# A change to a kernel

A Trainium2 kernel in raw Bass. Each change is traced through the code before it is run; then its result is given, and at the end why.

## The inputs

From the reference program:

~~~python
kernel_name = 'mk_audio_tower_d2_tok_aud1d512_r4_7bc3e2'
~~~

The reference program's inputs, by name, type and shape:

~~~text
x: float32 [64, 5000]
L0_tok_weight: float32 [16, 5000, 128]
L0_tok_bias: float32 [16, 128]
L0_tok_mask: float32 [5000, 128]
L0_attn_Wq: float32 [128, 512]
L0_attn_Wkv: float32 [128, 1024]
L0_attn_Wo: float32 [512, 128]
L0_attn_mu: float32 [2, 8, 64]
L0_attn_gamma: float32 [128]
L0_attn_beta: float32 [128]
L0_ffn_gate_w: float32 [64, 128]
L0_ffn_w1: float32 [64, 128, 128]
L0_ffn_w3: float32 [64, 128, 128]
L0_ffn_w2: float32 [64, 128, 128]
L0_ffn_sw1: float32 [128, 352]
L0_ffn_sw3: float32 [128, 352]
L0_ffn_sw2: float32 [352, 128]
L1_attn_ln1_g: float32 [128]
L1_attn_ln1_b: float32 [128]
L1_attn_Wq: float32 [128, 128]
L1_attn_bq: float32 [128]
L1_attn_Wk: float32 [128, 128]
L1_attn_bk: float32 [128]
L1_attn_Wv: float32 [128, 128]
L1_attn_bv: float32 [128]
L1_attn_Wo: float32 [128, 128]
L1_attn_bo: float32 [128]
L1_attn_ln2_g: float32 [128]
L1_attn_ln2_b: float32 [128]
L1_attn_W1: float32 [128, 512]
L1_attn_b1: float32 [512]
L1_attn_W2: float32 [512, 128]
L1_attn_b2: float32 [128]
L1_ffn_gate_w: float32 [8, 128]
L1_ffn_w1: float32 [8, 512, 128]
L1_ffn_w2: float32 [8, 128, 512]
L1_ffn_w3: float32 [8, 512, 128]
L1_ffn_sw1: float32 [512, 128]
L1_ffn_sw2: float32 [128, 512]
~~~

## The kernel

This version passes the check below. Parts that the changes do not touch are left out, as marked.

~~~python
from contextlib import ExitStack
import concourse.bass as bass
from concourse import mybir
F32 = mybir.dt.float32
F32R = mybir.dt.float32r
U32 = mybir.dt.uint32
ALU = mybir.AluOpType
ACT = mybir.ActivationFunctionType
AX = mybir.AxisListType
P = 128
S, B, D = 64, 16, 128
NT = S * B // P
ROWS = S * B
G = 5000
GT = G // P
GR = G - GT * P
NHEAD, DH = 8, 64
NC = NHEAD * DH // P
SCALE = DH ** -0.5
E0, K0 = 64, 8
SLOTS = 4
IS_CHUNKS = 3
H1, DH1 = 8, 16
# ... lines 24 to 29 stand in the diff
RING = 6
FEW = P * 3
def audio_tower(nc, a, out):
    ctx = ExitStack()
    with ctx:
        def sb(name, shape, dt=F32):
            return ctx.enter_context(nc.sbuf_tensor(name, shape, dt))
        def sem(name):
# ... lines 38 to 50 stand in the diff
        mu = sb("mu", [P, 2, NC])
        gate0 = sb("gate0", [P, E0])
# ... lines 53 to 66 left out
        H = sb("H", [P, NT, D])
        Y = sb("Y", [P, NT, D])
        XN = sb("XN", [P, NT, D])
# ... lines 70 to 74 left out
        over = ring[:].rearrange("p j n -> p (j n)")
# ... lines 76 to 85 left out
        LQ = [[sb(f"LQ{u}{n2}", [P, 2, NC, P]) for n2 in range(2)] for u in range(2)]
        RK = [[sb(f"RK{u}{n2}", [P, NC, P]) for n2 in range(2)] for u in range(2)]
        ksq = [sb(f"ksq{u}", [P, NC, P]) for u in range(2)]
        vt = [sb(f"vt{u}", [P, NHEAD * DH]) for u in range(2)]
# ... lines 90 to 96 left out
        XTh = sb("XTh", [P, ROWS], F32R)
        XTl = sb("XTl", [P, ROWS], F32R)
        few = [sb(f"few{u}", [P, FEW]) for u in range(SLOTS)]
        fewh13 = [sb(f"fewh13{u}", [P, 2 * P], F32R) for u in range(2)]
        fewl13 = [sb(f"fewl13{u}", [P, 2 * P], F32R) for u in range(2)]
        fewh2 = [sb(f"fewh2{u}", [P, P], F32R) for u in range(2)]
        fewl2 = [sb(f"fewl2{u}", [P, P], F32R) for u in range(2)]
        comb_b = [over[:, u * ROWS:(u + 1) * ROWS] for u in range(SLOTS)]
        act_s = [sb(f"act_s{u}", [P, 512]) for u in range(2)]
        act_g = [sb(f"act_g{u}", [P, 512]) for u in range(2)]
# ... lines 107 to 116 stand in the diff
        HN2 = HN
        VA = sb("VA", [P, NT, H1, DH1 + 1])
        qbd = [LQ[u][0][:].rearrange("p a c r -> p (a c) r") for u in range(2)]
        am = [LQ[u][1][:].rearrange("p a c r -> p (a c) r") for u in range(2)]
# ... lines 121 to 130 stand in the diff
            (mu[:].rearrange("p c k -> p (c k)"), a["mu_cols"]),
# ... lines 132 to 143 left out
        names = """first_loaded const_loaded tail_loaded tok_masked tok_used tok_done h0_ready fill_done va_filled ones_filled xn_ready
# ... lines 145 to 148 left out
            lmax_sub lexp comb_ready combT_done combT_copied comb_stored ht_done ht_copied
            few_loaded0 few_loaded1 few_loaded2 few_loaded3 row_loaded0 row_loaded1 row_loaded2 row_loaded3 w13h_ready w13l_ready w2h_ready w2l_ready
# ... lines 151 to 162 stand in the diff
        def steps(eng, step):
            def peeled(t):
                step(t, t % 2, lambda d: 0 <= t + d < NT)
            for t in range(-2, 2):
                peeled(t)
            with eng.Fori(1, NT // 2 - 1) as i:
                for u in range(2):
                    step(2 * i + u, u, lambda d: True)
# ... lines 171 to 186 stand in the diff
            return isinstance(w, int) and W1 <= w < W1 + C1
# ... lines 188 to 190 left out
        def _(sp):
# ... lines 192 to 196 left out
            with sp.Fori(1, GT // RING) as r:
                for j in range(RING):
                    sp.wait_ge(s["tok_used"], RING * (r - 1) + j + 1)
                    load_tile(r * RING + j, j)
            for j in range(GT % RING):
                k = GT // RING * RING + j
                sp.wait_ge(s["tok_used"], k - RING + 1)
                load_tile(k, j)
# ... lines 205 to 232 stand in the diff
                sp.dma_start(o[:, 4 * h:4 * h + 4, :], H[:, 4 * h:4 * h + 4, :]).then_inc(s["out_stored"], 16)
            sp.wait_ge(s["out_stored"], 32)
        @block.scalar
# ... lines 236 to 241 stand in the diff
                               ).then_inc(s["h0_ready"], 1)
            def attention(t, u, has):
                v = 1 - u
                if has(1):
                    act.wait_ge(s["k_done"], t + 2)
                    wait(act, "x_done", 2 * t)
                    for n2 in range(2):
                        rows = slice(S * n2, S * n2 + S)
# ... lines 250 to 253 left out
                if has(-1):
                    act.wait_ge(s["pT_done"], t)
                    wait(act, "pv_done", t - 2)
                    nc.scalar.copy(pT[v][:], bank[6][:].rearrange("p (c r) -> p c r", c=NC)).then_inc(s["pT_ready"], 1)
# ... lines 258 to 277 left out
                if has(2):
                    act.wait_ge(s["xT_done"], t + 3)
                    wait(act, "v_done", t + 1)
                    nc.scalar.copy(hT[u][:], bank[0][:, 0:P]).then_inc(s["hT_ready"], 1)
                if has(0):
                    act.wait_ge(s["e_ready"], t + 1)
                    nc.scalar.activation(sc[u][:], sc[u][:], ACT.Exp, scale=-1.0).then_inc(s["p_exp"], 1)
            steps(act, attention)
            def copy_transposed(n, h, b, dst):
                act.wait_ge(s["tr_done"], 2 * n + h + 1)
                src = bank[b][:] if len(dst.shape) == 2 else bank[b][:].rearrange("p (t d) -> p t d", d=D)
                nc.scalar.copy(dst, src).then_inc(s["tr_copied"], 1)
            def XT_half(h):
                return XT[:, 512 * h:512 * h + 512]
            def x_high(n, h):
                act.wait_ge(s["tr_copied"], 2 * n + h + 1)
                nc.scalar.copy(XTh[:, 512 * h:512 * h + 512], XT_half(h)).then_inc(s["xth_ready"], 1)
            def logits_copy(layer, e):
                for h in range(2):
# ... lines 297 to 306 stand in the diff
                wait(act, "h_done", 2 * (w - 1))
                wait(act, "w13l_ready", w - 1)
                nc.scalar.copy(fewh13[u % 2][:], few[u][:, 0:2 * P]).then_inc(s["w13h_ready"], 1)
            def w2_high(w, u):
# ... lines 311 to 321 stand in the diff
            def hidden_high(n, m):
# ... lines 323 to 342 stand in the diff
            x_high(0, 0)
            for h in range(2):
                act.wait_ge(s["ht_done"], h + 1)
                nc.scalar.copy(HT[:, 512 * h:512 * h + 512], bank[2 + h][:]).then_inc(s["ht_copied"], 1)
            w13_high(0, 0, 0)
            copy_transposed(0, 1, 1, XT_half(1))
# ... lines 349 to 356 stand in the diff
                copy_transposed(2, h, h, XT_half(h))
                cols = slice(512 * h, 512 * h + 512)
# ... lines 359 to 377 left out
            w13_high(W1, W1 // SLOTS, W1 % SLOTS)
            for h in range(2):
# ... lines 380 to 386 stand in the diff
            def roots(n, count):
# ... lines 388 to 393 left out
            def attention(t, u, has):
                if has(2):
# ... lines 396 to 399 left out
                    wait(pool, "xT_done", t + 1)
# ... lines 401 to 413 stand in the diff
            chunks(pool, chunk, 0)
            roots(6, 4)
            for T in range(NT):
                pool.wait_ge(s["qk_ready"], 2 * (T // 4) + 1)
                wait(pool, "at_done", 2 * (T - 1))
                pool.tensor_tensor(qbd[T % 2], QT[:, P * T:P * T + P].unsqueeze(1).broadcast_to([P, H1, P]),
                                   headmask[:].unsqueeze(2).broadcast_to([P, H1, P]), ALU.mult
# ... lines 421 to 426 stand in the diff
                base, n = 0, 0
                def __call__(self, ins):
                    self.n += 1
                    ins.then_inc(s["dve_step"], 1)
                def sync(self):
                    dve.wait_ge(s["dve_step"], self.base + self.n)
                def link(self, ins):
                    self(ins)
                    self.sync()
            chain = Chain()
# ... lines 437 to 452 left out
            def normalised(dst, src, h, n, signal=None, count=0):
                dve.wait_ge(s["rstd_ready"], n)
                for T in range(4 * h, 4 * h + 4):
                    ins = dve.tensor_scalar(dst[:, T, :], src[:, T, :], mv[:, T, 0:1], rstd[:, T:T + 1],
                                            ALU.subtract, ALU.mult)
                    if signal and T == 4 * h + 3:
                        ins.then_inc(s[signal], 1)
# ... lines 460 to 462 left out
                if signal:
                    dve.wait_ge(s[signal], count)
            def half(buf, h):
                return buf[:, 4 * h:4 * h + 4, :]
            def vec(n):
                return rowvec[:, n, :].unsqueeze(1).broadcast_to([P, 4, D])
            def mask(rows, slot_ap):
# ... lines 470 to 475 stand in the diff
                    other = slice(S * (1 - n2), S * (1 - n2) + S)
# ... lines 477 to 486 left out
            for h in range(2):
                dve.wait_ge(s["h0_ready"], h + 1)
                n = stats_of(H, h)
# ... lines 490 to 495 stand in the diff
                dve.wait_ge(s["xs_ready"], NT)
                normalised(XN, Y, h, n)
                chain.link(dve.tensor_tensor(half(XN, h), half(XN, h), vec(0), ALU.mult))
                chain.link(dve.tensor_tensor(half(XN, h), half(XN, h), vec(1), ALU.add))
                dve.tensor_tensor(half(H, h), half(H, h), half(XN, h), ALU.add).then_inc(s["hsum_ready"], 1)
# ... lines 501 to 559 left out
            def x_low(layer, h):
                cols = slice(512 * h, 512 * h + 512)
                dve.wait_ge(s["xth_ready"], 2 * layer + h + 1)
# ... lines 563 to 566 left out
            TAKEN = -3.0e38
            def router0_select():
                dve.wait_ge(s["logits_copied"], 2)
# ... lines 570 to 589 stand in the diff
                chain.sync()
                for T in range(NT):
# ... lines 592 to 603 stand in the diff
                                  ).then_inc(s["w13l_ready"], 1)
# ... lines 605 to 608 left out
            def hidden(n, m, gelu):
                dve.wait_ge(s["gated_ready"], n + 1)
                dve.wait_ge(s["h_done"], n + 1)
                wait(dve, "hidh_ready", n - 1)
                wait(dve, "hidl_ready", n - 1)
                if gelu:
                    dve.tensor_copy(hid[m % 2][:], act_g[m % 2][:]).then_inc(s["hid_ready"], 1)
# ... lines 616 to 622 left out
            def chunk(w, i, u, age):
                n = 2 * w
# ... lines 625 to 631 stand in the diff
                hidden(n + 1, 2 * u + 1, is_gelu(w))
                hidden_low(n, 2 * u)
# ... lines 634 to 639 stand in the diff
            x_low(0, 1)
            router0_select()
            chunks(dve, chunk, 0)
            for h in range(2):
                dve.wait_ge(s["ht_copied"], h + 1)
                dve.wait_ge(s["y_done"], 2 * W1 - 1 + h)
# ... lines 646 to 659 left out
                dve.tensor_tensor(half(HN, h), half(HN, h), vec(3), ALU.add).then_inc(s["norm_ready"], 1)
# ... lines 661 to 691 left out
                dve.tensor_tensor(half(HN2, h), half(HN2, h), vec(5), ALU.add).then_inc(s["norm_ready"], 1)
# ... lines 693 to 716 left out
            for h in range(2):
                dve.wait_ge(s["y_done"], 2 * WEND - 1 + h)
                dve.tensor_copy(HT[:, 512 * h:512 * h + 512], bank[4 + h][:]).then_inc(s["g_ready"], 1)
# ... lines 720 to 726 stand in the diff
                return pe.matmul(bank[h][S * b2:S * b2 + S, :], src[:, B * D:B * D + S],
                                 src[:, 1024 * b2 + 512 * h:1024 * b2 + 512 * h + 512], **flags)
            def tile_products(src):
                for h in range(2):
                    for b2 in range(2):
                        mm = tok_product(src, h, b2, start=False, stop=False)
                mm.then_inc(s["tok_used"], 1)
# ... lines 734 to 760 left out
            def attention(t, u, has):
# ... lines 762 to 814 left out
                if has(-1):
                    pe.wait_ge(s["vec0_ready"], t)
                    pe.wait_ge(s["vec1_ready"], t)
                    for c in range(NC):
                        mm = pe.matmul(bank[7][:, 2 * P:3 * P], vecT[v][:, c, :, :].rearrange("p b i -> p (b i)"),
                                       wo[:, c, :], start=(c == 0), stop=(c == NC - 1))
                    mm.then_inc(s["wo_done"], 1)
# ... lines 822 to 824 left out
            def transposed(src_tile, h, b, signal="tr_done"):
                for k in range(4):
                    tr = pe.transpose(bank[b][:, P * k:P * k + P], src_tile(4 * h + k), ident[:])
                tr.then_inc(s[signal], 1)
            def XT_tile(T):
                return XT[:, P * T:P * T + P]
            def logits(gate, e, h):
                for T in range(4 * h, 4 * h + 4):
# ... lines 833 to 842 stand in the diff
            pe.wait_ge(s["norm_ready"], 1)
# ... lines 844 to 847 left out
            pe.wait_ge(s["norm_ready"], 2)
            transposed(lambda T: XN[:, T, :], 1, 1)
# ... lines 850 to 855 stand in the diff
                return pe.matmul(dst, low, x_high, start=False, stop=stop)
            def units_in(w, n, m, u, h):
                cols = slice(512 * h, 512 * h + 512)
                wait(pe, "act_ready", n - 1)
                for j in range(1 if is_gelu(w) else 2):
                    if j == 1:
                        wait(pe, "hid_ready", n - 1)
                    c = slice(P * j, P * j + P)
                    mm = three(bank[2 * j + m % 2][:], fewh13[u % 2][:, c], fewl13[u % 2][:, c], XTh[:, cols], XTl[:, cols],
                               True, True)
                    if is_gelu(w) or j == 1:
                        mm.then_inc(s["h_done"], 1)
                    else:
                        mm.then_inc(s["h1_done"], 1)
# ... lines 870 to 875 left out
            def chunk(w, i, u, age):
                n, m = 2 * w, 2 * u
                pe.wait_ge(s["w13l_ready"], w + 1)
                if age == 0:
                    pe.wait_ge(s["xtl_ready"], 2 if w == 0 else 4)
                units_in(w, n, m, u, 0)
                if age == 2:
                    unit_out(w - 2, n - 3, m - 3, isinstance(w, int) and w in (2, W1 + 2), False)
                units_in(w, n + 1, m + 1, u, 1)
                if age:
                    unit_out(w - 1, n - 2, m - 2, age == 1, False)
                if is_last(w):
                    unit_out(w - 1, n - 1, m - 1, False, False)
# ... lines 889 to 897 stand in the diff
            for h in range(2):
                transposed(XT_tile, h, h)
            def rows_product(h, b, bias, terms, signal):
                pe.matmul(bank[b][:], onesrow[:, 0:P], bvob2[:, bias, :].unsqueeze(1).broadcast_to([1, 4, D]),
                          start=True, stop=True)
                for T in range(4 * h, 4 * h + 4):
                    for left, right in terms(T):
                        mm = pe.matmul(bank[b][:, D * (T % 4):D * (T % 4) + D], left, right, start=False,
                                       stop=True, skip_group_check=True)
                mm.then_inc(s[signal], 1)
            for h in range(2):
                pe.wait_ge(s["norm_ready"], 3 + h)
# ... lines 910 to 967 left out
            for h in range(2):
                pe.wait_ge(s["norm_ready"], 7 + h)
# ... lines 970 to 973 left out
            chunks(pe, chunk, 1)
# ... lines 975 to 980 stand in the diff
    from concourse.bass_utils import run_bass_kernel_spmd as run
# ... lines 982 to 984 left out
    arrays = {"tok_main": tok[:GT * P].reshape(GT, P, TOKW), "tok_tail": tok[GT * P:]}
# ... lines 986 to 988 left out
    arrays["headones"] = (p[:, None] // S == p[None, :] // S).astype(np.float32)
# ... lines 990 to 995 stand in the diff
              "L1_attn_ln1_b", "L1_attn_ln2_g", "L1_attn_ln2_b", "L1_attn_Wq", "L1_attn_Wk", "L1_attn_Wv",
              "L1_attn_Wo", "L1_attn_W1", "L1_attn_W2"):
        arrays[n] = x[n]
    for n in ("L1_attn_bq", "L1_attn_bk"):
        arrays[n] = x[n].reshape(D, 1)
    for n in ("L1_attn_bv", "L1_attn_bo", "L1_attn_b2"):
        arrays[n] = x[n].reshape(1, D)
# ... lines 1003 to 1007 left out
    few0 = np.zeros((IS_CHUNKS + E0, P, 3, P), np.float32)
# ... lines 1009 to 1014 left out
    few0[IS_CHUNKS:, :, 0] = x["L0_ffn_w1"]
# ... lines 1016 to 1027 stand in the diff
    a = {n: nc.dram_tensor(f"in_{n}", v.shape, F32, kind="ExternalInput").ap() for n, v in arrays.items()}
# ... lines 1029 to 1032 left out
~~~

## The check

Each version is built for the chip and then run in the instruction-level simulator with its race detector on. The run must end, and the outputs must be finite and agree with the reference within bounds. A version can fail by a data race, a semaphore race, a deadlock, NaN or inf, wrong values, a read of memory that it has not written, or a refusal by the build. The simulator fills memory that was never written with NaN and refuses most reads of bytes that still belong to an earlier tile. The race detector takes semaphore waits and drains, with what follows from them, as order. Queue order serves between TensorE's matmuls and transposes, except in the row-tile case below; on another engine it does not order a compute instruction's write after an earlier compute instruction's read, whatever the distance. It also counts as data races, when nothing orders them, two engines on one PSUM bank and 32-partition quadrant, reads included; two matmuls from different row tiles of one tiling mode into one bank and quadrant; and two Pool instructions in which different Q7 cores both read or both write the same 16 partitions, the cores being counted from each operand's start partition. A wait on an engine's compute instruction covers its earlier compute instructions. Most reads of SBUF or PSUM bytes last written under another tensor's name are refused, padding included.

## Change 1, to the kernel above

~~~diff
--- before.py
+++ after.py
@@ -24,6 +24,7 @@
 FF = 512
 E1, I1 = 8, 512
 C1 = I1 // P
+MT = (ROWS - E1) // P + E1
 EPS = 1e-5
 DEN_MIN = 1e-6
 TOKW = B * D + S + D
@@ -38,13 +39,19 @@
             return ctx.enter_context(nc.semaphore(name))
         bank = [ctx.enter_context(nc.psum_tensor(f"bank{i}", [P, 512], F32)) for i in range(8)]
         comb_rows0 = nc.dram_tensor("comb_rows0", [E0, ROWS], F32).ap()
-        comb_rows1 = nc.dram_tensor("comb_rows1", [E1 * C1, ROWS], F32).ap()
+        x_grouped = nc.dram_tensor("x_grouped", [MT * P, D], F32).ap()
+        y_grouped = nc.dram_tensor("y_grouped", [MT * P, D], F32).ap()
         ident = sb("ident", [P, P])
         headones = sb("headones", [P, P])
         causal = sb("causal", [P, P])
         headmask = sb("headmask", [P, H1])
         iota8 = sb("iota8", [P, E1])
         onesrow = sb("onesrow", [1, 512])
+        before_p = sb("before_p", [P, P])
+        allones = sb("allones", [P, P])
+        before_e = sb("before_e", [P, E1, E1])
+        steps128 = sb("steps128", [P, MT])
+        row_id = sb("row_id", [P, 1])
         wq = sb("wq", [P, NHEAD * DH])
         wkv = sb("wkv", [P, 2 * NHEAD * DH])
         wo = sb("wo", [P, NC, D])
@@ -107,10 +114,9 @@
         hid = [sb(f"hid{u}", [P, 512]) for u in range(2)]
         hidh = [sb(f"hidh{u}", [P, 512], F32R) for u in range(4)]
         hidl = [sb(f"hidl{u}", [P, 512], F32R) for u in range(4)]
-        lg = sb("lg", [P, NT, E0])
-        lgr = sb("lgr", [P, NT, E0])
-        comb = sb("comb", [P, NT, E0])
-        combT = sb("combT", [E0, ROWS])
+        lg, lgr = (vt[u][:].rearrange("p (t e) -> p t e", e=E0) for u in range(2))
+        comb = ksq[0][:].rearrange("p c r -> p (c r)").rearrange("p (t e) -> p t e", e=E0)
+        combT = LQ[1][0][0:E0, :, :, :].rearrange("p a c r -> p (a c r)")
         mx = sb("mx", [P, NT, 8])
         mxi = sb("mxi", [P, NT, 8], U32)
         rs8 = sb("rs8", [P, NT])
@@ -121,10 +127,40 @@
         den = sb("den", [P, NT, H1])
         rden = sb("rden", [P, NT, H1])
         AO = XN
+        onehot = sb("onehot", [P, NT, E1])
+        rank = sb("rank", [P, NT, E1])
+        counts = sb("counts", [P, E1])
+        cmp8 = sb("cmp8", [P, E1, NT])
+        full = sb("full", [P, E1])
+        base = sb("base", [P, E1])
+        ends = sb("ends", [P, E1])
+        cmp_e = sb("cmp_e", [P, MT, E1])
+        tile_e = sb("tile_e", [P, MT])
+        place = sb("place", [P, NT])
+        place_i = sb("place_i", [P, NT], U32)
+        wrow_i = sb("wrow_i", [P, MT], U32)
+        places = [0]
+        def region(n):
+            places[0] += n
+            return over[:, places[0] - n:places[0]]
+        e13 = [region(2 * I1) for u in range(2)]
+        e2 = [region(C1 * D) for u in range(2)]
+        e13h = [XTh[:], sb("e13h1", [P, 2 * I1], F32R)[:]]
+        e13l = [XTl[:], sb("e13l1", [P, 2 * I1], F32R)[:]]
+        e2h = [hidh[2 + u][:] for u in range(2)]
+        e2l = [hidl[2 + u][:] for u in range(2)]
+        xgh = [fewh2[u][:] for u in range(2)]
+        xgl = [fewl2[u][:] for u in range(2)]
+        assert places[0] <= 10 * ROWS
+        places[0] = 11 * ROWS
+        xg = [region(D) for u in range(2)]
+        yg = [region(D) for u in range(2)]
         bias0, bias1 = (LQ[u][0][0:1, :, :, :].rearrange("p a c r -> p (a c r)") for u in range(2))
         consts = [
             (onesrow[:], a["onesrow"]),
             (bias0, a["tok_bias_row"][:, 0:B * D // 2]), (bias1, a["tok_bias_row"][:, B * D // 2:]),
+            (before_p[:], a["before_p"]), (allones[:], a["allones"]), (steps128[:], a["steps128"]),
+            (before_e[:].rearrange("p e f -> p (e f)"), a["before_e"]), (row_id[:], a["row_id"]),
             (ident[:], a["ident"]), (headones[:], a["headones"]),
             (wq[:], a["L0_attn_Wq"]), (wkv[:], a["L0_attn_Wkv"]),
             (wo[:], a["L0_attn_Wo"].rearrange("(c p) d -> p c d", p=P)),
@@ -151,12 +187,15 @@
             h1_done h_done act_ready gated_ready hid_ready hidh_ready hidl_ready y_done g_ready
             qk1_done erq_ready qk_ready v1_done va_ready qbd_ready at_done am_ready
             num_done ao_ready wo1_done x2_ready ff1_done ft_ready ff2_done
+            onehot_ready rank_done places_ready rows_cleared cleared rows_scattered
+            e13_loaded0 e13_loaded1 e2_loaded0 e2_loaded1 xg_loaded0 xg_loaded1 e13h_ready e13l_ready e2h_ready
+            e2l_ready xgT_done xgh_ready xgl_ready s1_done s3_done silu_ready hs_ready hsT_done hsh_ready hsl_ready
+            yg_done yg_ready yg_stored y_gathered shared_done shared_added
             out_ready out_stored""".split()
         s = {n: sem(n) for n in names}
         tok_loaded = [sem(f"tok_loaded{j}") for j in range(RING)]
         W1 = IS_CHUNKS + E0
-        WEND = W1 + C1 + E1 * C1
-        FIRST_ROUTED = (IS_CHUNKS, W1 + C1)
+        WEND = W1 + C1
         def wait(eng, name, value):
             if not isinstance(value, int) or value > 0:
                 eng.wait_ge(s[name], value)
@@ -171,16 +210,29 @@
             for t in range(NT - 2, NT + 1):
                 peeled(t)
         def chunks(eng, body, layer):
-            first, end = ((0, W1), (W1, WEND))[layer]
-            loop0 = -(-(FIRST_ROUTED[layer] + 1) // SLOTS)
-            loop1 = end // SLOTS
-            for w in range(first, SLOTS * loop0):
-                body(w, w // SLOTS, w % SLOTS, min(w - first, 2))
-            with eng.Fori(loop0, loop1) as i:
+            if layer == 1:
+                for w in range(W1, WEND):
+                    body(w, w // SLOTS, w % SLOTS, min(w - W1, 2))
+                return
+            for w in range(SLOTS):
+                body(w, 0, w, min(w, 2))
+            with eng.Fori(1, W1 // SLOTS) as i:
                 for u in range(SLOTS):
                     body(SLOTS * i + u, i, u, 2)
-            for w in range(SLOTS * loop1, end):
+            for w in range(W1 // SLOTS * SLOTS, W1):
                 body(w, w // SLOTS, w % SLOTS, 2)
+        def routed(eng, step):
+            def peeled(t):
+                step(t, t % 2, lambda d: 0 <= t + d < MT)
+            for t in range(-1, 4):
+                peeled(t)
+            with eng.Fori(2, (MT - 1) // 2) as i:
+                for u in range(2):
+                    step(2 * i + u, u, lambda d: True)
+            for t in range((MT - 1) // 2 * 2, MT + 2):
+                peeled(t)
+        def slot_loads(t, u):
+            return 16 * (t // 2 + 1) if isinstance(t, int) else 8 * (t - u) + 16
         def is_last(w):
             return isinstance(w, int) and w + 1 in (W1, WEND)
         def is_gelu(w):
@@ -205,28 +257,35 @@
             sp.wait_ge(s["tok_used"], GT // RING * RING - RING + GT % RING + 1)
             sp.dma_start(tail, a["tok_tail"]).then_inc(s["tail_loaded"], 16)
             def load_chunk(w, i, u, age, layer):
-                few_dram, rows = (a["few0"], comb_rows0) if layer == 0 else (a["few1"], comb_rows1)
-                base = 0 if layer == 0 else W1
+                few_dram, first = ((a["few0"], 0), (a["few1"], W1))[layer]
                 wait(sp, "w2l_ready", w - 3)
-                sp.dma_start(few[u][:], few_dram[bass.ds(w - base, 1), :, :].rearrange("e p n -> (e p) n")
+                sp.dma_start(few[u][:], few_dram[bass.ds(w - first, 1), :, :].rearrange("e p n -> (e p) n")
                              ).then_inc(s[f"few_loaded{u}"], 16)
+                if layer == 1:
+                    return
                 wait(sp, "gated_ready", 2 * (w - 3))
                 if isinstance(w, int) and w == 0:
                     sp.wait_ge(s["tok_done"], 2)
-                if isinstance(w, int) and w == W1:
-                    sp.wait_ge(s["ff2_done"], 2)
-                if isinstance(w, int) and w < FIRST_ROUTED[layer]:
+                if isinstance(w, int) and w < IS_CHUNKS:
                     row = a["ones_row"].partition_broadcast(P)
                 else:
-                    first = FIRST_ROUTED[layer]
-                    if isinstance(w, int) and w == first:
-                        sp.wait_ge(s["combT_copied"], 2 * layer + 2)
-                        sp.dma_start(rows, combT[0:rows.shape[0], :]).then_inc(s["comb_stored"], 16)
-                        sp.wait_ge(s["comb_stored"], 16 * (layer + 1))
-                    row = rows[bass.ds(w - first, 1), :].rearrange("a n -> (a n)").partition_broadcast(P)
+                    if isinstance(w, int) and w == IS_CHUNKS:
+                        sp.wait_ge(s["combT_copied"], 2)
+                        sp.dma_start(comb_rows0, combT).then_inc(s["comb_stored"], 16)
+                        sp.wait_ge(s["comb_stored"], 16)
+                    row = comb_rows0[bass.ds(w - IS_CHUNKS, 1), :].rearrange("a n -> (a n)").partition_broadcast(P)
                 sp.dma_start(comb_b[u], row).then_inc(s[f"row_loaded{u}"], 16)
             for layer in range(2):
                 chunks(sp, lambda *k: load_chunk(*k, layer), layer)
+            def grouped(t, u, has):
+                if has(1):
+                    wait(sp, "xgT_done", t)
+                    sp.dma_start(xg[1 - u], x_grouped[bass.ds(P * (t + 1), P), :]).then_inc(s[f"xg_loaded{1 - u}"], 16)
+                if has(-2):
+                    sp.wait_ge(s["yg_ready"], t - 1)
+                    sp.dma_start(y_grouped[bass.ds(P * (t - 2), P), :], yg[u]).then_inc(s["yg_stored"], 16)
+            sp.wait_ge(s["rows_scattered"], 16 * NT)
+            routed(sp, grouped)
             o = out.rearrange("(t s) b d -> (s b) t d", s=P // B)
             for h in range(2):
                 sp.wait_ge(s["out_ready"], h + 1)
@@ -236,6 +295,9 @@
         def _(act):
             for n, (dst, src) in enumerate(consts):
                 act.dma_start(dst, src).then_inc(s["first_loaded" if n < N_FIRST else "const_loaded"], 16)
+            act.wait_ge(s["rows_cleared"], 1)
+            act.dma_start(x_grouped.rearrange("(t p) d -> p t d", p=P), Y[:, 0:1, :].broadcast_to([P, MT, D])
+                          ).then_inc(s["cleared"], 16)
             for h in range(2):
                 act.wait_ge(s["tok_done"], h + 1)
                 nc.scalar.copy(H[:, 4 * h:4 * h + 4, :], bank[h][:].rearrange("p (t d) -> p t d", d=D)
@@ -297,10 +359,10 @@
                     act.wait_ge(s["logits_done"], 2 * layer + h + 1)
                     nc.scalar.copy(lg[:, 4 * h:4 * h + 4, 0:e], bank[6 + h][:, 0:4 * e].rearrange(
                         "p (t e) -> p t e", e=e)).then_inc(s["logits_copied"], 1)
-            def comb_transposed(layer, n):
+            def comb_transposed():
                 for h in range(2):
-                    act.wait_ge(s["combT_done"], 2 * layer + h + 1)
-                    nc.scalar.copy(combT[0:n, 512 * h:512 * h + 512], bank[6 + h][0:n, :]
+                    act.wait_ge(s["combT_done"], h + 1)
+                    nc.scalar.copy(combT[:, 512 * h:512 * h + 512], bank[6 + h][0:E0, :]
                                    ).then_inc(s["combT_copied"], 1)
             def w13_high(w, i, u):
                 act.wait_ge(s[f"few_loaded{u}"], 16 * (i + 1))
@@ -311,11 +373,8 @@
                 wait(act, "y_done", 2 * (w - 1))
                 wait(act, "w2l_ready", w - 1)
                 nc.scalar.copy(fewh2[u % 2][:], few[u][:, 2 * P:]).then_inc(s["w2h_ready"], 1)
-            def activate(n, m, gelu, gelu_units):
-                if gelu:
-                    act.wait_ge(s["h_done"], n + 1)
-                else:
-                    act.wait_ge(s["h1_done"], n + 1 - gelu_units)
+            def activate(n, m, gelu):
+                act.wait_ge(s["h_done" if gelu else "h1_done"], n + 1)
                 wait(act, "gated_ready", n - 1)
                 nc.scalar.activation(act_s[m % 2][:], bank[m % 2][:], ACT.Gelu if gelu else ACT.Silu
                                      ).then_inc(s["act_ready"], 1)
@@ -323,20 +382,18 @@
                 act.wait_ge(s["hid_ready"], n + 1)
                 wait(act, "y_done", n - 3)
                 nc.scalar.copy(hidh[m % 4][:], hid[m % 2][:]).then_inc(s["hidh_ready"], 1)
-            def chunk(w, i, u, age, gelu_units):
+            def chunk(w, i, u, age):
                 n = 2 * w
                 if not is_last(w):
                     w13_high(w + 1, i + (u + 1) // SLOTS, (u + 1) % SLOTS)
-                activate(n, 2 * u, is_gelu(w), gelu_units)
+                activate(n, 2 * u, is_gelu(w))
                 if age:
                     hidden_high(n - 1, 2 * u - 1)
-                activate(n + 1, 2 * u + 1, is_gelu(w), gelu_units)
+                activate(n + 1, 2 * u + 1, is_gelu(w))
                 hidden_high(n, 2 * u)
                 w2_high(w, u)
                 if isinstance(w, int) and w == 1:
-                    comb_transposed(0, E0)
-                if isinstance(w, int) and w == W1 + 1:
-                    comb_transposed(1, E1 * C1)
+                    comb_transposed()
                 if is_last(w):
                     hidden_high(n + 1, 2 * u + 1)
             copy_transposed(0, 0, 0, XT_half(0))
@@ -349,8 +406,8 @@
             x_high(0, 1)
             logits_copy(0, E0)
             act.wait_ge(s["lmax_sub"], 1)
-            nc.scalar.activation(comb[:], comb[:], ACT.Exp).then_inc(s["lexp"], 1)
-            chunks(act, lambda *k: chunk(*k, gelu_units=0), 0)
+            nc.scalar.activation(comb, comb, ACT.Exp).then_inc(s["lexp"], 1)
+            chunks(act, chunk, 0)
             for h in range(2):
                 copy_transposed(1, h, h, H[:, 4 * h:4 * h + 4, :])
             for h in range(2):
@@ -380,7 +437,35 @@
                 copy_transposed(5, h, h, XT_half(h))
                 x_high(5, h)
             logits_copy(1, E1)
-            chunks(act, lambda *k: chunk(*k, gelu_units=2 * C1), 1)
+            chunks(act, chunk, 1)
+            def grouped(t, u, has):
+                v = 1 - u
+                if has(-2):
+                    act.wait_ge(s["hsT_done"], t - 1)
+                    wait(act, "yg_done", t - 3)
+                    nc.scalar.copy(hidh[u][:], bank[4][:]).then_inc(s["hsh_ready"], 1)
+                if has(0):
+                    act.wait_ge(s["s1_done"], t + 1)
+                    wait(act, "hs_ready", t - 1)
+                    nc.scalar.activation(act_s[u][:], bank[2 * u][:], ACT.Silu).then_inc(s["silu_ready"], 1)
+                if has(1):
+                    act.wait_ge(s[f"e13_loaded{v}"], slot_loads(t + 1, v))
+                    wait(act, "s3_done", t)
+                    wait(act, "e13l_ready", t)
+                    nc.scalar.copy(e13h[v], e13[v]).then_inc(s["e13h_ready"], 1)
+                if has(-2):
+                    act.wait_ge(s["yg_done"], t - 1)
+                    wait(act, "yg_stored", 16 * (t - 3))
+                    nc.scalar.copy(yg[u], bank[5][:, 0:D]).then_inc(s["yg_ready"], 1)
+                if has(1):
+                    act.wait_ge(s["xgT_done"], t + 2)
+                    nc.scalar.copy(xgh[v], bank[6][:, 0:P]).then_inc(s["xgh_ready"], 1)
+                if has(0):
+                    act.wait_ge(s[f"e2_loaded{u}"], slot_loads(t, u))
+                    wait(act, "yg_done", t - 1)
+                    wait(act, "e2l_ready", t - 1)
+                    nc.scalar.copy(e2h[u], e2[u]).then_inc(s["e2h_ready"], 1)
+            routed(act, grouped)
         @block.gpsimd
         def _(pool):
             pool.memset(neg_half[:], -0.5).then_inc(s["fill_done"], 1)
@@ -401,13 +486,17 @@
                     pool.tensor_copy(xs[u][:], XN[:, bass.ds(t + 2, 1), :].rearrange("p a d -> p (a d)")
                                      ).then_inc(s["xs_ready"], 1)
             def chunk(w, i, u, age):
-                pool.wait_ge(s[f"row_loaded{u}"], 16 * (i + 1))
+                if not is_gelu(w):
+                    pool.wait_ge(s[f"row_loaded{u}"], 16 * (i + 1))
                 for h in range(2):
                     n = 2 * w + h
                     pool.wait_ge(s["act_ready"], n + 1)
                     wait(pool, "hid_ready", n - 1)
-                    pool.tensor_tensor(act_g[h][:], act_s[h][:], comb_b[u][:, 512 * h:512 * h + 512], ALU.mult
-                                       ).then_inc(s["gated_ready"], 1)
+                    if is_gelu(w):
+                        pool.tensor_copy(act_g[h][:], act_s[h][:]).then_inc(s["gated_ready"], 1)
+                    else:
+                        pool.tensor_tensor(act_g[h][:], act_s[h][:], comb_b[u][:, 512 * h:512 * h + 512], ALU.mult
+                                           ).then_inc(s["gated_ready"], 1)
             roots(0, 2)
             steps(pool, attention)
             roots(2, 4)
@@ -421,6 +510,30 @@
                                    ).then_inc(s["qbd_ready"], 1)
             roots(10, 4)
             chunks(pool, chunk, 1)
+            pool.wait_ge(s["places_ready"], 2)
+            pool.wait_ge(s["cleared"], 16)
+            pool.wait_ge(s["norm_ready"], 8)
+            for T in range(NT):
+                pool.indirect_dma_start(x_grouped, bass.IndirectOffsetOnAxis(ap=place_i[:, T:T + 1], axis=0),
+                                        XN[:, T, :], None).then_inc(s["rows_scattered"], 16)
+            def expert_rows(t, dst, src, signal):
+                pool.indirect_dma_start(dst, None, src, bass.IndirectOffsetOnAxis(ap=wrow_i[:, t:t + 1], axis=0)
+                                        ).then_inc(s[signal], 16)
+            for t in range(-1, MT):
+                u, v = t % 2, (t + 1) % 2
+                if t + 1 < MT:
+                    wait(pool, "e13l_ready", t)
+                    expert_rows(t + 1, e13[v], a["expert13"], f"e13_loaded{v}")
+                    wait(pool, "e2l_ready", t)
+                    expert_rows(t + 1, e2[v], a["expert2"], f"e2_loaded{v}")
+                if t >= 0:
+                    pool.wait_ge(s["e2h_ready"], t + 1)
+                    pool.tensor_tensor(e2l[u], e2[u], e2h[u].bitcast(F32), ALU.subtract).then_inc(s["e2l_ready"], 1)
+            pool.wait_ge(s["yg_stored"], 16 * MT)
+            for T in range(NT):
+                pool.indirect_dma_start(Y[:, T, :], None, y_grouped,
+                                        bass.IndirectOffsetOnAxis(ap=place_i[:, T:T + 1], axis=0)
+                                        ).then_inc(s["y_gathered"], 16)
         @block.vector
         def _(dve):
             class Chain:
@@ -470,6 +583,7 @@
                 w = slot_ap[:, 0:B * D].rearrange("p (b d) -> p b d", d=D)
                 m = slot_ap[:, B * D + S:].unsqueeze(1).broadcast_to([rows, B, D])
                 dve.tensor_tensor(w, w, m, ALU.mult).then_inc(s["tok_masked"], 1)
+            dve.memset(Y[:, 0, :], 0.0).then_inc(s["rows_cleared"], 1)
             dve.memset(VA[:].rearrange("p t h d -> p (t h d)"), 1.0).then_inc(s["va_filled"], 1)
             for u in range(2):
                 for n2 in range(2):
@@ -490,6 +604,7 @@
             for h in range(2):
                 normalised(XN, H, h, n - 1 + h, "xn_ready", h + 1)
             dve.wait_ge(s["const_loaded"], N_CONSTS)
+            dve.wait_ge(s["cleared"], 16)
             before = chain.n
             roots0 = []
             def output_added(h, n):
@@ -570,20 +685,20 @@
                 for T in range(NT):
                     chain(dve.max(mx[:, T, :], lg[:, T, :]))
                 chain.sync()
-                dve.tensor_tensor(comb[:], lg[:], mx[:, :, 0:1].broadcast_to([P, NT, E0]), ALU.subtract
+                dve.tensor_tensor(comb, lg, mx[:, :, 0:1].broadcast_to([P, NT, E0]), ALU.subtract
                                   ).then_inc(s["lmax_sub"], 1)
                 for T in range(NT):
                     chain(dve.match_replace(lgr[:, T, :], mx[:, T, :], lg[:, T, :], TAKEN))
                 chain.sync()
-                chain.link(dve.tensor_scalar(lgr[:], lgr[:], TAKEN, None, ALU.is_equal))
+                chain.link(dve.tensor_scalar(lgr, lgr, TAKEN, None, ALU.is_equal))
             def router0_weights():
                 dve.wait_ge(s["lexp"], 1)
-                chain.link(dve.tensor_tensor(comb[:], comb[:], lgr[:], ALU.mult))
-                chain.link(dve.tensor_reduce(rs8[:], comb[:], AX.X, ALU.add))
+                chain.link(dve.tensor_tensor(comb, comb, lgr, ALU.mult))
+                chain.link(dve.tensor_reduce(rs8[:], comb, AX.X, ALU.add))
                 chain.link(dve.reciprocal(rs8[:], rs8[:]))
-                dve.tensor_tensor(comb[:], comb[:], rs8[:].unsqueeze(2).broadcast_to([P, NT, E0]), ALU.mult
+                dve.tensor_tensor(comb, comb, rs8[:].unsqueeze(2).broadcast_to([P, NT, E0]), ALU.mult
                                   ).then_inc(s["comb_ready"], 1)
-            def router1():
+            def router1_select():
                 dve.wait_ge(s["logits_copied"], 4)
                 for T in range(NT):
                     chain(dve.max(mx[:, T, :], lg[:, T, 0:E1]))
@@ -592,12 +707,32 @@
                     chain(dve.max_index(mxi[:, T, :], mx[:, T, :], lg[:, T, 0:E1]))
                 chain.sync()
                 chain.link(dve.tensor_copy(rs8[:], mxi[:, :, 0]))
-                chain.link(dve.tensor_tensor(lgr[:, :, 0:E1], iota8[:].unsqueeze(1).broadcast_to([P, NT, E1]),
-                                             rs8[:].unsqueeze(2).broadcast_to([P, NT, E1]), ALU.is_equal))
-                for c in range(C1):
-                    ins = dve.tensor_copy(comb[:, :, 0:E1 * C1].rearrange("p t (e c) -> p t e c", c=C1)[:, :, :, c],
-                                          lgr[:, :, 0:E1])
-                ins.then_inc(s["comb_ready"], 1)
+                dve.tensor_tensor(onehot[:], iota8[:].unsqueeze(1).broadcast_to([P, NT, E1]),
+                                  rs8[:].unsqueeze(2).broadcast_to([P, NT, E1]), ALU.is_equal
+                                  ).then_inc(s["onehot_ready"], 1)
+            def router1_places():
+                dve.wait_ge(s["rank_done"], 2)
+                chain.link(dve.tensor_reduce(counts[:], bank[7][:, 0:NT * E1].rearrange("p (t e) -> p e t", e=E1),
+                                             AX.X, ALU.add))
+                chain.link(dve.tensor_tensor(cmp8[:], counts[:].unsqueeze(2).broadcast_to([P, E1, NT]),
+                                             steps128[:, 0:NT].unsqueeze(1).broadcast_to([P, E1, NT]), ALU.is_gt))
+                chain.link(dve.tensor_reduce(full[:], cmp8[:], AX.X, ALU.add))
+                chain.link(dve.tensor_tensor(cmp8[:, :, 0:E1], before_e[:],
+                                             full[:].unsqueeze(1).broadcast_to([P, E1, E1]), ALU.mult))
+                chain.link(dve.tensor_reduce(base[:], cmp8[:, :, 0:E1], AX.X, ALU.add))
+                chain.link(dve.tensor_tensor(rank[:], bank[6][:, 0:NT * E1].rearrange("p (t e) -> p t e", e=E1),
+                                             base[:].unsqueeze(1).broadcast_to([P, NT, E1]), ALU.add))
+                chain.link(dve.tensor_tensor(rank[:], rank[:], onehot[:], ALU.mult))
+                chain.link(dve.tensor_reduce(place[:], rank[:], AX.X, ALU.add))
+                dve.tensor_copy(place_i[:], place[:]).then_inc(s["places_ready"], 1)
+                chain.link(dve.scalar_tensor_tensor(out=ends[:], in0=full[:], scalar=float(P), in1=base[:],
+                                                    op0=ALU.mult, op1=ALU.add))
+                chain.link(dve.tensor_tensor(cmp_e[:], steps128[:].unsqueeze(2).broadcast_to([P, MT, E1]),
+                                             ends[:].unsqueeze(1).broadcast_to([P, MT, E1]), ALU.is_ge))
+                chain.link(dve.tensor_reduce(tile_e[:], cmp_e[:], AX.X, ALU.add))
+                chain.link(dve.tensor_scalar(tile_e[:], tile_e[:], float(E1 - 1), float(P), ALU.min, ALU.mult))
+                dve.tensor_scalar(wrow_i[:], tile_e[:], row_id[:, 0:1], None, ALU.add
+                                  ).then_inc(s["places_ready"], 1)
             def w13_low(w, u):
                 dve.wait_ge(s["w13h_ready"], w + 1)
                 dve.tensor_tensor(fewl13[u % 2][:], few[u][:, 0:2 * P], fewh13[u % 2][:].bitcast(F32), ALU.subtract
@@ -625,7 +760,7 @@
                 if not is_last(w):
                     w13_low(w + 1, (u + 1) % SLOTS)
                 if isinstance(w, int) and w == W1:
-                    router1()
+                    router1_select()
                 hidden(n, 2 * u, is_gelu(w))
                 if age:
                     hidden_low(n - 1, 2 * u - 1)
@@ -634,6 +769,8 @@
                 w2_low(w, u)
                 if isinstance(w, int) and w == 0:
                     router0_weights()
+                if isinstance(w, int) and w == W1:
+                    router1_places()
                 if is_last(w):
                     hidden_low(n + 1, 2 * u + 1)
             w13_low(0, 0)
@@ -720,7 +857,36 @@
             for h in range(2):
                 dve.wait_ge(s["tr_done"], 2 * 6 + h + 1)
                 dve.tensor_tensor(half(H, h), half(H, h), bank[h][:].rearrange("p (t d) -> p t d", d=D), ALU.add
-                                  ).then_inc(s["out_ready"], 1)
+                                  ).then_inc(s["shared_added"], 1)
+            def grouped(t, u, has):
+                v = 1 - u
+                if has(-2):
+                    dve.wait_ge(s["hsh_ready"], t - 1)
+                    dve.tensor_tensor(hidl[u][:], bank[4][:], hidh[u][:].bitcast(F32), ALU.subtract
+                                      ).then_inc(s["hsl_ready"], 1)
+                if has(0):
+                    dve.wait_ge(s["silu_ready"], t + 1)
+                    dve.wait_ge(s["s3_done"], t + 1)
+                    wait(dve, "hsT_done", t - 1)
+                    dve.tensor_tensor(hid[u][:], bank[2 * u + 1][:], act_s[u][:], ALU.mult).then_inc(s["hs_ready"], 1)
+                if has(1):
+                    dve.wait_ge(s["e13h_ready"], t + 2)
+                    dve.tensor_tensor(e13l[v], e13[v], e13h[v].bitcast(F32), ALU.subtract
+                                      ).then_inc(s["e13l_ready"], 1)
+                    dve.wait_ge(s["xgh_ready"], t + 2)
+                    dve.tensor_tensor(xgl[v], bank[6][:, 0:P], xgh[v].bitcast(F32), ALU.subtract
+                                      ).then_inc(s["xgl_ready"], 1)
+            routed(dve, grouped)
+            for h in range(2):
+                for T in range(4 * h, 4 * h + 4):
+                    dve.wait_ge(s["y_gathered"], 16 * (T + 1))
+                    dve.wait_ge(s["shared_added"], 2)
+                    ins = dve.tensor_tensor(H[:, T, :], H[:, T, :], Y[:, T, :], ALU.add)
+                    if T % 4 == 3:
+                        ins.then_inc(s["out_ready"], 1)
+                    else:
+                        chain(ins)
+                chain.sync()
         @block.tensor
         def _(pe):
             def tok_product(src, h, b2, **flags):
@@ -833,10 +999,10 @@
                     k = e * (T % 4)
                     mm = pe.matmul(bank[6 + h][:, k:k + e], XT_tile(T), gate[:], start=True, stop=True)
                 mm.then_inc(s["logits_done"], 1)
-            def comb_transposed(e, layer):
-                pe.wait_ge(s["comb_ready"], layer + 1)
+            def comb_transposed():
+                pe.wait_ge(s["comb_ready"], 1)
                 for T in range(NT):
-                    mm = pe.matmul(bank[6 + T // 4][0:e, P * (T % 4):P * (T % 4) + P], comb[:, T, 0:e], ident[:],
+                    mm = pe.matmul(bank[6 + T // 4][0:E0, P * (T % 4):P * (T % 4) + P], comb[:, T, :], ident[:],
                                    start=True, stop=True)
                     if T % 4 == 3:
                         mm.then_inc(s["combT_done"], 1)
@@ -850,6 +1016,16 @@
             for h in range(2):
                 pe.wait_ge(s["tr_copied"], h + 1)
                 logits(gate0, E0, h)
+            def ranks():
+                pe.wait_ge(s["onehot_ready"], 1)
+                chosen = onehot[:].rearrange("p t e -> p (t e)")
+                n = NT * E1
+                pe.matmul(bank[6][:, 0:n], before_p[:], chosen, start=True, stop=True)
+                for k in range(1, NT):
+                    mm = pe.matmul(bank[6][:, E1 * k:n], allones[:], chosen[:, 0:n - E1 * k], start=False, stop=True,
+                                   skip_group_check=True)
+                mm.then_inc(s["rank_done"], 1)
+                pe.matmul(bank[7][:, 0:n], allones[:], chosen, start=True, stop=True).then_inc(s["rank_done"], 1)
             def three(dst, high, low, x_high, x_low, start, stop):
                 pe.matmul(dst, high, x_high, start=start, stop=False)
                 pe.matmul(dst, high, x_low, start=False, stop=False)
@@ -889,9 +1065,9 @@
                     unit_out(w, n, m, False, True)
                     unit_out(w, n + 1, m + 1, False, True)
                 if isinstance(w, int) and w == 1:
-                    comb_transposed(E0, 0)
-                if isinstance(w, int) and w == W1 + 1:
-                    comb_transposed(E1 * C1, 1)
+                    comb_transposed()
+                if isinstance(w, int) and w == W1:
+                    ranks()
             pe.wait_ge(s["ht_copied"], 2)
             chunks(pe, chunk, 0)
             pe.wait_ge(s["g_ready"], 2)
@@ -975,6 +1151,42 @@
             for h in range(2):
                 pe.wait_ge(s["g_ready"], 3 + h)
                 transposed(lambda T: HT[:, P * T:P * T + P], h, h)
+            def grouped(t, u, has):
+                v = 1 - u
+                if has(0):
+                    pe.wait_ge(s["xgl_ready"], t + 1)
+                    pe.wait_ge(s["e13l_ready"], t + 1)
+                    wait(pe, "silu_ready", t - 1)
+                    for j in range(2):
+                        if j == 1:
+                            wait(pe, "hs_ready", t - 1)
+                        c = slice(I1 * j, I1 * j + I1)
+                        pe.matmul(bank[2 * u + j][:], xgh[u], e13h[u][:, c], start=True, stop=False)
+                        pe.matmul(bank[2 * u + j][:], xgh[u], e13l[u][:, c], start=False, stop=False)
+                        pe.matmul(bank[2 * u + j][:], xgl[u], e13h[u][:, c], start=False, stop=True
+                                  ).then_inc(s[("s1_done", "s3_done")[j]], 1)
+                if has(-2):
+                    pe.wait_ge(s["hsl_ready"], t - 1)
+                    pe.wait_ge(s["e2l_ready"], t - 1)
+                    wait(pe, "yg_ready", t - 2)
+                    for c in range(C1):
+                        k = slice(P * c, P * c + P)
+                        pe.matmul(bank[5][:, 0:D], hidh[u][:, k], e2h[u][:, k], start=(c == 0), stop=False)
+                        pe.matmul(bank[5][:, 0:D], hidh[u][:, k], e2l[u][:, k], start=False, stop=False)
+                        mm = pe.matmul(bank[5][:, 0:D], hidl[u][:, k], e2h[u][:, k], start=False, stop=(c == C1 - 1))
+                    mm.then_inc(s["yg_done"], 1)
+                if has(1):
+                    pe.wait_ge(s[f"xg_loaded{v}"], slot_loads(t + 1, v))
+                    wait(pe, "xgl_ready", t + 1)
+                    pe.transpose(bank[6][:, 0:P], xg[v], ident[:]).then_inc(s["xgT_done"], 1)
+                if has(-1):
+                    pe.wait_ge(s["hs_ready"], t)
+                    wait(pe, "hsl_ready", t - 1)
+                    for c in range(C1):
+                        mm = pe.transpose(bank[4][:, P * c:P * c + P], hid[v][:, P * c:P * c + P], ident[:])
+                    mm.then_inc(s["hsT_done"], 1)
+            pe.wait_ge(s["shared_added"], 2)
+            routed(pe, grouped)
 def kernel(**inputs):
     import numpy as np
     import concourse.bacc as bacc
@@ -990,6 +1202,12 @@
     arrays["causal"] = ((p[:, None] // B == p[None, :] // B) & (p[:, None] <= p[None, :])).astype(np.float32)
     arrays["headmask"] = (p[:, None] // DH1 == np.arange(H1)[None, :]).astype(np.float32)
     arrays["iota8"] = np.tile(np.arange(E1, dtype=np.float32), (P, 1))
+    arrays["before_p"] = (p[:, None] < p[None, :]).astype(np.float32)
+    arrays["allones"] = np.ones((P, P), np.float32)
+    e = np.arange(E1)
+    arrays["before_e"] = np.tile((P * (e[None, :] < e[:, None])).astype(np.float32).reshape(1, -1), (P, 1))
+    arrays["steps128"] = np.tile(P * np.arange(MT, dtype=np.float32), (P, 1))
+    arrays["row_id"] = p[:, None].astype(np.float32)
     arrays["onesrow"] = np.ones((1, 512), np.float32)
     arrays["ones_row"] = np.ones(ROWS, np.float32)
     for n in ("L0_attn_Wq", "L0_attn_Wkv", "L0_attn_Wo", "L0_attn_gamma", "L0_attn_beta", "L1_attn_ln1_g",
@@ -1016,12 +1234,12 @@
     few0[IS_CHUNKS:, :, 1] = x["L0_ffn_w3"]
     few0[IS_CHUNKS:, :, 2] = x["L0_ffn_w2"]
     arrays["few0"] = few0.reshape(-1, P, FEW)
-    few1 = np.zeros((E1 * C1 + C1, P, 3, P), np.float32)
-    few1[C1:, :, 0] = x["L1_ffn_w1"].reshape(E1 * C1, P, D).transpose(0, 2, 1)
-    few1[C1:, :, 1] = x["L1_ffn_w3"].reshape(E1 * C1, P, D).transpose(0, 2, 1)
-    few1[C1:, :, 2] = x["L1_ffn_w2"].reshape(E1, D, C1, P).transpose(0, 2, 3, 1).reshape(E1 * C1, P, D)
-    few1[:C1, :, 0] = x["L1_ffn_sw1"].reshape(C1, P, D).transpose(0, 2, 1)
-    few1[:C1, :, 2] = x["L1_ffn_sw2"].reshape(D, C1, P).transpose(1, 2, 0)
+    few1 = np.zeros((C1, P, 3, P), np.float32)
+    few1[:, :, 0] = x["L1_ffn_sw1"].reshape(C1, P, D).transpose(0, 2, 1)
+    few1[:, :, 2] = x["L1_ffn_sw2"].reshape(D, C1, P).transpose(1, 2, 0)
+    arrays["expert13"] = np.concatenate([x["L1_ffn_w1"].transpose(0, 2, 1), x["L1_ffn_w3"].transpose(0, 2, 1)],
+                                        axis=2).reshape(E1 * D, 2 * I1)
+    arrays["expert2"] = x["L1_ffn_w2"].reshape(E1, D, C1, P).transpose(0, 3, 2, 1).reshape(E1 * P, C1 * D)
     arrays["few1"] = few1.reshape(-1, P, FEW)
     arrays = {n: np.ascontiguousarray(v) for n, v in arrays.items()}
     nc = bacc.Bacc("TRN2", target_bir_lowering=False, num_devices=1)
~~~

### Trace

1. Hunks in order.
- MT = (1024-8)//128+8 = 15. DRAM `x_grouped` and `y_grouped` are [1920,128]; five constants are new.
- `lg`, `lgr`, `comb` and `combT` become views of vt, ksq[0] and LQ[1][0].
- New router tiles, regions of `over`, and aliases of XTh, XTl, hidh, hidl and fewh2/fewl2.
- 32 new semaphores; WEND = 71; new `chunks` and `routed`.
- SP: no rows in layer 1, grouped loads and stores. ACT: clearing DMA, grouped copies and Silu.
- Pool: gelu copy, scatter, expert gathers, e2l, final gather.
- DVE: Y memset, router1 split, grouped step, final add. PE: ranks, grouped step. Host arrays follow.

2. Space. Removed: 3*2048+4096 = 10240 bytes a partition. Added: e13h1 and e13l1 8192, plus about 2904 of small tiles. Growth is near 0.9 KiB, and the total cannot be formed from the printed lines. `over` is 6*2240 = 13440 elements wide. e13 and e2 end at 3072, and xg and yg end at 11264+512 = 11776. Both fit. What else lives in `over` at lines 76-85 is not printed.

3. Do the new views fit? vt is 512 = 8*64, ksq[0] is 4*128 = 512, and LQ[1][0] on 64 partitions is 1024. combT is read by SP's store; `comb_stored` is waited on before the row loads, and Pool passes `row_loaded` before it writes qbd[1]. Ordered.

4. Clearing. DVE memsets Y[:,0,:] and raises `rows_cleared`; ACT waits 1 and issues the DMA; DVE waits `cleared` 16 before its attention work touches Y. Pool also waits `cleared` before the scatter. The broadcast is on a source, which may repeat.

5. `chunks`. Layer 0 runs w = 0..3, the loop at i = 1..15 gives 4..63, then 64..66. Layer 1 runs 67..70, all gelu. w=67 uses slot 3, i=16, and waits for 272; slot 3 loads are w = 3, 7, ..., 67. The count agrees. `activate` now waits `h_done` n+1 for gelu, which every gelu unit raises. Pool's `row_loaded` wait is dropped along with those loads.

6. Ranks. PE puts before_p times chosen in bank 6 with start, then for k=1..7 adds allones times the tiles k earlier. Tile T gets tiles 0..T-1, so it is a running rank. The first matmul covers all 64 columns, so the later ones accumulate. Bank 7 holds the column sums. ACT's reads of 6/7 ended before `logits_copied` 4, hence before `onehot_ready`. DVE waits `rank_done` 2, and each instruction has one PSUM input. counts > 0,128,... gives the ceiling; base and ends follow. Tile bound: (1024+8*127)/128 gives 15. tile_e is capped at 7, so weight rows stay below 1024. Each dependent step is linked.

7. Scatter. Pool reads XN after `norm_ready` 8. The visible last norms write HN2 and the lines 693-716 are left out, so who makes 7 and 8 is not shown. SP waits `rows_scattered` 128, the full sum of all eight, so no partial value is used.

8. `routed`. Peeled -1..3, loop i=2..6 gives t=4..13, then 14..16. slot_loads at t=4 for tile 5, v=1: 8*(5-1)+16 = 48; the third load of slot 1 (tiles 1, 3, 5) makes 48. Correct.

9. Expert slots. For tile t+1 Pool waits `e13l_ready` t and `e2l_ready` t, so both readers of tile t-1 are past. ACT writes e13h[v] after `s3_done` t and `e13l_ready` t. e2h[u] waits `yg_done` t-1 and `e2l_ready` t-1. Pool writes e2l[u] after `e2h_ready`, which inherits that. The separate e13_loaded0/1 and e2_loaded0/1 give each slot its own counter, with one load in flight on it.

10. Banks. Bank 6: PE transposes, ACT copies, DVE subtracts after `xgh_ready`, and PE returns after `xgl_ready` t+1. Bank 4: the same shape, with `hsl_ready` t-1. Bank 5: `yg_ready` t-2. Banks 2u and 2u+1: `silu_ready` t-1 and `hs_ready` t-1. hidh[u] waits `yg_done` t-3, and hid[u] waits `hsT_done` t-1. On entry `shared_added` 2 covers DVE's earlier reads of banks 0/1 and, by its program, 4/5.

11. Is there a cycle? PE step t needs xgl and e13l from others' step t-1. ACT step t needs `s1_done` t+1, then `yg_done` t-1, then `xgT_done` t+2, and PE gives them in that order. DVE's hsl follows ACT's hsh, and hs follows silu. Pool has issued load t+1 before it waits `e2h_ready` t+1. No cycle appears.

12. Does `yg_stored` identify the store it stands for? SP at step t waits `yg_ready` t-1 and issues store t-2, incrementing one semaphore by 16. ACT waits `yg_stored` 16*(t-3) before it rewrites yg[u].
- t=2: ACT writes yg[0]; SP issues store 0.
- t=3: ACT's wait value is 0, so it writes yg[1]; SP issues store 1 with no wait on store 0.
- t=4: ACT waits for 16 and rewrites yg[0], which store 0 reads. Stores 0 and 1 may both be in flight.

The Trainium skill's DMA page says completion is not FIFO per issuing engine, and that two DMAs in flight on one semaphore can fill each other's count. So 16 can be met by parts of store 1 while store 0 still reads `yg[0]`. SP's other wait, `xgT_done`, says nothing about these two stores. Does anything else hold store 1 back? Nothing printed does. A later step, t=10, is alike: the wait is for 112 with stores 6 and 7 outstanding.

13. The same question for `y_gathered`. Pool issues eight gathers in a row after `yg_stored` 240, with no wait between them, all on one semaphore. DVE waits 16*(T+1) for T = 0..7 and reads Y[:,T,:] at once. The wait for 16 can be met by any of the eight increments; only 128 is unambiguous. For T=0..6 nothing else orders the gather of Y[:,T,:] before the read. This holds on every schedule, since the gathers are issued unordered.

14. By contrast, `first_loaded`, `const_loaded`, `rows_scattered` and the final `yg_stored` 240 are waited at their totals, and the ring and slot loads have a semaphore each. The two partial waits are the places without that protection.

15. Weighing. Arithmetic, PSUM banks, slots and loop bounds close. Two waits can be met by different increments: `yg_stored` from t=4, met first, and `y_gathered` for T < 7. The expectation is a semaphore race reported at one of them, with a data race on yg or Y as its consequence. The remaining doubt is whether the detector takes DMAs of one queue as ordered, and the unprinted layout of `over`.

Verdict before the run: it fails with a semaphore race (chance of passing: 27 in 100).

### Result

The version failed with a semaphore race.

~~~text
SemaphoreRace: Activation (I-1116) waits for semaphore $218 yg_stored >= 192, which can be met by SP (I-305) (incremented it to 192) and also by SP (I-309) (incremented it to 208): on hardware the wait may pass after either.
~~~

## Trying a fix

Step 12 found this fault. Activation's `yg_stored >= 192` is `16 * (t - 3)` at t = 15, counting stores 0 to 11; SP's 208 is store 12's. Each `yg` slot needs its own count. Step 13's `y_gathered` waits need the full 128.

~~~diff
--- before.py
+++ after.py
@@ -191,5 +191,5 @@
             e13_loaded0 e13_loaded1 e2_loaded0 e2_loaded1 xg_loaded0 xg_loaded1 e13h_ready e13l_ready e2h_ready
             e2l_ready xgT_done xgh_ready xgl_ready s1_done s3_done silu_ready hs_ready hsT_done hsh_ready hsl_ready
-            yg_done yg_ready yg_stored y_gathered shared_done shared_added
+            yg_done yg_ready yg_stored0 yg_stored1 y_gathered shared_added
             out_ready out_stored""".split()
         s = {n: sem(n) for n in names}
@@ -284,5 +284,5 @@
                 if has(-2):
                     sp.wait_ge(s["yg_ready"], t - 1)
-                    sp.dma_start(y_grouped[bass.ds(P * (t - 2), P), :], yg[u]).then_inc(s["yg_stored"], 16)
+                    sp.dma_start(y_grouped[bass.ds(P * (t - 2), P), :], yg[u]).then_inc(s[f"yg_stored{u}"], 16)
             sp.wait_ge(s["rows_scattered"], 16 * NT)
             routed(sp, grouped)
@@ -456,5 +456,5 @@
                 if has(-2):
                     act.wait_ge(s["yg_done"], t - 1)
-                    wait(act, "yg_stored", 16 * (t - 3))
+                    wait(act, f"yg_stored{u}", 8 * (t - u) - 16)
                     nc.scalar.copy(yg[u], bank[5][:, 0:D]).then_inc(s["yg_ready"], 1)
                 if has(1):
@@ -530,5 +530,6 @@
                     pool.wait_ge(s["e2h_ready"], t + 1)
                     pool.tensor_tensor(e2l[u], e2[u], e2h[u].bitcast(F32), ALU.subtract).then_inc(s["e2l_ready"], 1)
-            pool.wait_ge(s["yg_stored"], 16 * MT)
+            pool.wait_ge(s["yg_stored0"], 16 * ((MT + 1) // 2))
+            pool.wait_ge(s["yg_stored1"], 16 * (MT // 2))
             for T in range(NT):
                 pool.indirect_dma_start(Y[:, T, :], None, y_grouped,
@@ -880,5 +881,5 @@
             for h in range(2):
                 for T in range(4 * h, 4 * h + 4):
-                    dve.wait_ge(s["y_gathered"], 16 * (T + 1))
+                    dve.wait_ge(s["y_gathered"], 16 * NT)
                     dve.wait_ge(s["shared_added"], 2)
                     ins = dve.tensor_tensor(H[:, T, :], H[:, T, :], Y[:, T, :], ALU.add)
~~~

Store t-2 follows `yg_ready` t-1, which follows Activation's wait for store t-4, so each slot has one store in flight. At t = 15 the count is 96, at t = 16 it is 112; Pool's totals are 128 and 112. All eight gathers land before any Y read. Dropping the unused `shared_done` keeps the semaphore total. The main remaining risk is a fault that the stop hid, in the final gathers, in the left-out layout of `over`, or in the values. Chance of passing: 80 in 100.

The patched version passed the check.

The pass confirms the two slot counts together with the full `y_gathered` wait; no run tested either alone, and the patched version was not run on a chip. It cures the fault rather than quieting the check: ACT still overlaps the store of the other slot. Given up is the overlap of DVE's first additions with the later gathers, since every tile now waits for 128. The try's word "needs" is too strict: a count for each slot and the full 128 are one cure, and a wait between the transfers or a semaphore for each gather would also order them.

## Why change 1 failed

The deciding rule is in the Trainium skill's DMA page: completion is not FIFO per issuing engine, and increments of two DMAs in flight on one semaphore mix. A partial wait is safe if every later increment is ordered after it, or after the increments it counted.

Before the change, neither the `yg` stores nor the final gathers existed. By that page a chip is exposed too: ACT could overwrite `yg[1]` while its store still reads it (not run).

The trace in hindsight. Steps 12 and 13 decided it. The first run named only `yg_stored`. The `y_gathered` waits were mended in the same patch, so no run shows them reported.

Step 15 expected `yg_stored` "from t=4, met first"; the report is t = 15. The message does not say why. A likely reason is that, up to t = 14, ACT has already waited at step t-1 for `xgT_done` t+1. That rests on the load of tile t, which SP issued after the store of tile t-4. Within one ring the load's increment is a strongly ordered write, which lands only after every earlier write, the store's increment included. At t = 15 there is no tile 15 to load. Step 12's claim that at t = 4 store 0 may still be reading `yg[0]`, and its "alike" for t = 10, would then be wrong where the load and the store use the same rings: the trace looked at SP's `xgT_done` wait and missed the one that ACT makes a step earlier.

Step 2's growth is loosely rounded: 8192 + 2904 - 10240 is 856 bytes, nearer 0.8 than 0.9 KiB. Step 14 puts `first_loaded` among the totals though its wait is not printed, and step 7 leaves `norm_ready` 7 and 8 to left-out lines. As to step 15's doubt, the result settles that SP's queue order alone does not make the wait at t = 15 safe for the checker.

To carry over. When a change puts several DMA transfers on one semaphore, list which transfers may be in flight at each wait below the total, the last steps of the pipeline included, and ask whether a later one's increments can meet it.
